# A change to a kernel

A Trainium2 kernel in raw Bass. Each change is traced through the code before it is run; then its result is given, and at the end why.

## The inputs

From the reference program:

~~~python
kernel_name = 'mk_hybrid_d2_jaxref_r8_94bdb5'
~~~

The reference program's inputs, by name, type and shape:

~~~text
L0_attn_a_x: float32 [16, 512, 128]
L0_attn_a_WQ: float32 [128, 128]
L0_attn_a_bQ: float32 [128]
L0_attn_a_WK: float32 [128, 128]
L0_attn_a_bK: float32 [128]
L0_attn_a_WV: float32 [128, 128]
L0_attn_a_bV: float32 [128]
L0_attn_a_WO: float32 [128, 128]
L0_attn_a_bO: float32 [128]
L0_attn_a_rel_pos_table: float32 [511, 16]
L0_attn_b_in_proj_w: float32 [512, 128]
L0_attn_b_conv_w: float32 [256, 4]
L0_attn_b_conv_b: float32 [256]
L0_attn_b_x_proj_w: float32 [40, 256]
L0_attn_b_dt_proj_w: float32 [256, 8]
L0_attn_b_dt_proj_b: float32 [256]
L0_attn_b_A_log: float32 [256, 16]
L0_attn_b_Dp: float32 [256]
L0_attn_b_out_proj_w: float32 [128, 256]
L0_ffn_wf: float32 [128, 128]
L0_ffn_uf: float32 [128, 128]
L0_ffn_bf: float32 [128]
L0_ffn_wi: float32 [128, 128]
L0_ffn_ui: float32 [128, 128]
L0_ffn_bi: float32 [128]
L0_ffn_wc: float32 [128, 128]
L0_ffn_uc: float32 [128, 128]
L0_ffn_bc: float32 [128]
L0_ffn_wo: float32 [128, 128]
L0_ffn_uo: float32 [128, 128]
L0_ffn_bo: float32 [128]
L0_ffn_in_c: float32 [128]
L1_attn_a_Wq: float32 [128, 128]
L1_attn_a_bq: float32 [128]
L1_attn_a_Wl: float32 [128, 32]
L1_attn_a_bl: float32 [32]
L1_attn_a_Wk: float32 [32, 128]
L1_attn_a_bk: float32 [128]
L1_attn_a_Wv: float32 [32, 128]
L1_attn_a_bv: float32 [128]
L1_attn_a_Wo: float32 [128, 128]
L1_attn_a_bo: float32 [128]
L1_attn_b_Wq: float32 [128, 128]
L1_attn_b_Wk: float32 [128, 128]
L1_attn_b_Wv: float32 [128, 128]
L1_attn_b_Wo: float32 [128, 128]
L1_ffn_router_w: float32 [8, 128]
L1_ffn_expert_w1: float32 [8, 512, 128]
L1_ffn_expert_w2: float32 [8, 128, 512]
~~~

## The kernel

This version passes the check below. Parts that the changes do not touch are left out, as marked.

~~~python
import itertools
from contextlib import ExitStack
import concourse.bass as bass
from concourse import mybir
F32 = mybir.dt.float32
BF16 = mybir.dt.bfloat16
I32 = mybir.dt.int32
ds = bass.ds
ALU = mybir.AluOpType
ACT = mybir.ActivationFunctionType
X = mybir.AxisListType.X
P = 128
NB = 16
T = 512
NTOK = NB * T
HEADS, DK = 16, 8
# ... lines 17 to 34 left out
    def sb(self, name, shape, dt=F32):
        return self.ctx.enter_context(self.nc.sbuf_tensor(self.prefix + name, shape, dt))
    def ps(self, name, shape, dt=F32):
        return self.ctx.enter_context(self.nc.psum_tensor(self.prefix + name, shape, dt))
    def sem(self, name):
        self.sems.append(self.nc.alloc_semaphore(self.prefix + name))
        return self.sems[-1]
# ... lines 42 to 45 left out
def load_x(core, x_dram, x, ident, constant_loads):
    D = 4
# ... lines 48 to 54 left out
        turned = ph.sem("turned")
        copied = ph.sem("copied")
        ident_loaded = ph.sem("ident_loaded")
        block = ph.block()
# ... lines 59 to 93 left out
def store_x(core, out_dram, x, ident):
    D = 4
# ... lines 96 to 101 left out
        turned = ph.sem("turned")
        copied = ph.sem("copied")
        stored = [ph.sem(f"stored{u}") for u in range(D)]
        block = ph.block()
# ... lines 106 to 146 left out
        self.square, self.rstd = ph.sb("square", [P, 2, T]), ph.sb("rstd", [P, 2, T])
        self.centred, self.squared = ph.sem("centred"), ph.sem("squared")
        self.var_mm, self.var_read = ph.sem("var_mm"), ph.sem("var_read")
        self.rstd_ready, self.normed = ph.sem("rstd_ready"), ph.sem("normed")
# ... lines 151 to 161 left out
    def squares(self, act, n):
        act.wait_ge(self.centred, n + 1)
        if n >= 2:
            act.wait_ge(self.var_mm, n - 1)
        act.activation(self.square[:, n % 2], self.cen_ps[:, n % self.CB], ACT.Square).then_inc(self.squared, 1)
    def deviation(self, eng, n):
        eng.wait_ge(self.var_mm, n + 1)
        if n >= 2:
            eng.wait_ge(self.normed, n - 1)
        rstd, var = self.rstd[:, n % 2], self.var_ps[:, n % self.VB]
        eng.activation(rstd, var, ACT.Ln, bias=self.w["eps"]).then_inc(self.var_read, 1)
        eng.wait_ge(self.var_read, n + 1)
        eng.activation(rstd, rstd, ACT.Exp, scale=-0.5).then_inc(self.rstd_ready, 1)
# ... lines 175 to 182 left out
        block = ph.block()
# ... lines 184 to 225 left out
        block = ph.block()
# ... lines 227 to 299 left out
E, FFN = 8, 512
# ... lines 301 to 303 left out
R = 256
C = R // P
HB = T // R
BANKS = FC // HB
TILES = (TOPK * NTOK + E * (R - 1)) // R
ROW = P + 2
# ... lines 310 to 313 left out
QT = T // P
WIDE = P + E
RING_ROWS = 2
TABLES = ("home", "nowhere", "region", "earlier", "tri", "ones", "tile_no")
class Routing:
    def __init__(self, ph, x, router, given, norm_w, rows_dram, plan, scratch, empty_now):
# ... lines 320 to 325 left out
        self.nothing = scratch[:, 0:FILLS * C * ROW].rearrange("p (k c f) -> p k c f", c=C, f=ROW)
        self.staged_x = ph.sb("staged_x", [P, T])
        self.turn_w = ph.sb("turn_w", [P, WIDE])
        self.raw = ph.sb("raw", [P, QT, WIDE])
        self.rows = ph.sb("rows", [P, RING_ROWS, TOPK, QT, ROW])
        self.square, self.rstd = ph.sb("square", [P, QT, P]), ph.sb("rstd", [P, QT])
        self.sums = ph.sb("sums", [P, QT])
        self.logits = ph.sb("logits", [P, QT, E])
        self.differ, self.ahead = ph.sb("differ", [P, QT, E, E]), ph.sb("ahead", [P, QT, E, E])
        self.half, self.pairs = ph.sb("half", [P, QT, E, E // 2]), ph.sb("pairs", [P, QT, E, 2])
# ... lines 336 to 344 left out
        self.index = ph.sb("index", [P, RING_ROWS, TOPK, QT], I32)
        self.x_staged, self.raw_read, self.rstd_ready = ph.sem("x_staged"), ph.sem("raw_read"), ph.sem("rstd_ready")
        self.squared, self.lead_ready, self.log_ready = ph.sem("squared"), ph.sem("lead_ready"), ph.sem("log_ready")
        self.parts_ready, self.part_ready = ph.sem("parts_ready"), ph.sem("part_ready")
        self.chosen_ready, self.counted = ph.sem("chosen_ready"), ph.sem("counted")
        self.located, self.marked = ph.sem("located"), ph.sem("marked")
        self.emptied, self.filled = ph.sem("emptied"), ph.sem("filled")
        self.begun, self.planned = ph.sem("begun"), ph.sem("planned")
# ... lines 353 to 359 stand in the diff
        self.tile_begun = ph.sb("tile_begun", [P, TILES, E])
        self.of_tile = [ph.sb(name, [P, TILES]) for name in ("expert", "begin", "start", "beyond", "spare")]
        self.tail = ph.sb("tail", [P, E], I32)
# ... lines 363 to 372 stand in the diff
        pe.wait_ge(self.chosen_ready, m + 1)
        picks = self.chosen[:, :, :].rearrange("p t e -> p (t e)")
        for k, name in enumerate(("tri", "ones")):
            at = COUNTS_AT + QT * E * k
# ... lines 377 to 388 stand in the diff
        then(eng.tensor_scalar(self.differ[:, :, :, :], self.differ[:, :, :, :], 0.0, None, ALU.is_equal))
        then(eng.tensor_tensor(self.differ[:, :, :, :], self.differ[:, :, :, :],
                               self.tables["earlier"].unsqueeze(1).to_broadcast(shape), ALU.mult))
        then(eng.tensor_tensor(self.ahead[:, :, :, :], self.ahead[:, :, :, :], self.differ[:, :, :, :], ALU.add))
        then(eng.tensor_tensor(self.half[:, :, :, :], self.ahead[:, :, :, 0:4], self.ahead[:, :, :, 4:8], ALU.add))
        then(eng.tensor_tensor(self.pairs[:, :, :, :], self.half[:, :, :, 0:2], self.half[:, :, :, 2:4], ALU.add))
        then(eng.tensor_tensor(self.rank[:, :, :], self.pairs[:, :, :, 0], self.pairs[:, :, :, 1], ALU.add))
        for r in range(TOPK):
            then(eng.tensor_scalar(self.is_rank[:, r], self.rank[:, :, :], float(r), None, ALU.is_equal))
        eng.tensor_tensor(self.chosen[:, :, :], self.is_rank[:, 0], self.is_rank[:, 1], ALU.add
                          ).then_inc(self.chosen_ready, 1)
        both = [P, TOPK, QT, E]
        then(eng.tensor_tensor(self.masked[:, :, :, :], self.is_rank[:, :, :, :],
                               self.logits[:, :, :].unsqueeze(1).to_broadcast(both), ALU.mult))
        self.folded(eng, then, self.best)
        if m >= 1:
            eng.wait_ge(self.parts_ready, m)
        eng.tensor_tensor(self.behind[:, :], self.best[:, 1], self.best[:, 0], ALU.subtract).then_inc(self.lead_ready, 1)
    def folded(self, eng, then, out):
# ... lines 408 to 414 stand in the diff
        by = self.rstd[:, :].unsqueeze(2).to_broadcast([P, QT, P])
        for r in range(TOPK):
            eng.tensor_tensor(self.rows[:, u, r, :, 0:P], self.raw[:, :, 0:P], by, ALU.mult).then_inc(self.raw_read, 1)
        eng.tensor_copy(self.rows[:, u, :, :, P + 1].bitcast(I32), self.tables["home"][:, :, QT * m:QT * m + QT]
                        ).then_inc(self.rows_ready, 1)
    def parts(self, eng, m):
        eng.wait_ge(self.log_ready, 2 * m + 2)
        eng.wait_ge(self.lead_ready, m + 1)
        eng.tensor_tensor(self.part_log[:, 1], self.behind[:, :], self.norm_log[:, :], ALU.subtract)
        eng.tensor_scalar(self.part_log[:, 0], self.norm_log[:, :], -1.0, None, ALU.mult).then_inc(self.parts_ready, 1)
    def locate(self, eng, then, m):
        u = m % RING_ROWS
        eng.wait_ge(self.counted, m + 1)
        now, following = self.base[:, m % 2], self.base[:, 1 - m % 2]
        for t in range(QT):
            then(eng.tensor_tensor(now[:, t + 1], now[:, t], self.counts[:, 1, t], ALU.add))
        eng.tensor_copy(following[:, 0], now[:, QT])
        then(eng.tensor_tensor(self.place[:, :, :], self.counts[:, 0], now[:, 0:QT], ALU.add))
        both = [P, TOPK, QT, E]
        then(eng.tensor_tensor(self.masked[:, :, :, :], self.is_rank[:, :, :, :],
                               self.place[:, :, :].unsqueeze(1).to_broadcast(both), ALU.mult))
        self.folded(eng, then, self.slot)
        eng.tensor_copy(self.index[:, u], self.slot[:, :, :]).then_inc(self.located, 1)
        eng.wait_ge(self.part_ready, m + 1)
        eng.wait_ge(self.rows_ready, m + 1)
        eng.tensor_copy(self.rows[:, u, :, :, P], self.part[:, :, :]).then_inc(self.marked, 1)
    def scatter(self, pool, m, at, to):
        u = m % RING_ROWS
        if at == 0:
            pool.wait_ge(self.raw_read, TOPK * m + TOPK)
            pool.wait_ge(self.located, m + 1)
            pool.wait_ge(self.marked, m + 1)
        for k in range(at, to):
            r, t = k // QT, k % QT
            pool.indirect_dma_start(self.rows_dram, bass.IndirectOffsetOnAxis(self.index[:, u, r, t:t + 1], 0),
                                    self.rows[:, u, r, t, :], None).then_inc(self.sent[u], 16)
# ... lines 451 to 472 left out
    def finish(self, dve, then):
        plan, begun, tile_no = self.plan, self.tile_begun, self.tables["tile_no"]
# ... lines 475 to 482 left out
        then(dve.tensor_tensor_scan(out=upto[:, :], data0=self.tables["ones"][:, 0:E], data1=number[:, :], initial=0.0,
                                    op0=ALU.mult, op1=ALU.add))
# ... lines 485 to 502 left out
def run_tiles(core, rows_dram, back_dram, w_dram, ident, plan):
    RAW, WB, YB = 8, 4, 3
    with core.phase() as ph:
        raw = ph.sb("raw", [P, RAW, C, ROW])
# ... lines 507 to 514 left out
        turned, xt_ready = ph.sem("turned"), ph.sem("xt_ready")
# ... lines 516 to 518 left out
        block = ph.block()
# ... lines 520 to 546 left out
        def _(pe):
            def turn(j):
# ... lines 549 to 551 left out
                for c in range(C):
                    mm = pe.transpose(xt_ps[:, j % 2, c * P:(c + 1) * P], raw[:, j % RAW, c, 0:P], ident[:, :])
                mm.then_inc(turned, 1)
            def up(j, f):
# ... lines 556 to 561 left out
                mm = pe.matmul(hid_ps[:, j % HB, k, at:at + R], wb[:, j % WB, f * P:(f + 1) * P], xt[:, j % 2],
# ... lines 563 to 629 left out
def add_back(core, x, back_dram, ident):
    D = 4
# ... lines 632 to 636 left out
        block = ph.block()
# ... lines 638 to 672 left out
def project(core, x, stacks, v_dram, w):
    latent, rotary = "wl" in w, "cos" in w
    C = 32 if latent else P
    PB, XB = 3, 4
    SIDES = 2 if rotary else 1
    VB = 1 if rotary else 2
    with core.phase() as ph:
# ... lines 680 to 683 left out
        parts = ph.sb("parts", [P, 3, 2, PB, T], BF16)
# ... lines 685 to 700 left out
        block = ph.block()
# ... lines 702 to 705 left out
        def _(pe):
            def sides(n):
# ... lines 708 to 725 left out
                for c in range(4):
                    mm = pe.matmul(v_ps[:, n % VB, c * P:(c + 1) * P], src[:, c * P:(c + 1) * P], w["wv"],
# ... lines 728 to 861 left out
def attend(core, x, stacks, v_dram, shift_dram, w, scale, causal, bias=None, routed=None):
# ... lines 863 to 868 left out
    else:
# ... lines 870 to 872 left out
        misc_at = dict(MT=1, OT=3, WO=6, BT=7, RA=6, RB=6)
# ... lines 874 to 876 left out
    place = {c: tile_at[i] + at for i, tile in enumerate(tiles) for at, _, c, _ in tile}
# ... lines 878 to 884 stand in the diff
    def bank(v, g, pair, i, r):
        return (USES_OF_GROUP * (4 * v + g) + 2 * NTILE * pair + 2 * i + r) % RING
    with core.phase() as ph:
# ... lines 888 to 901 left out
        o_ps, misc = ph.ps("o_ps", [P, T]), ph.ps("misc", [P, T])
# ... lines 903 to 917 left out
        rt = Routing(ph, x, *routed) if routed else None
        shift_ready = ph.sem("shift_ready")
        inverted = ph.sem("inverted")
        block = ph.block()
# ... lines 922 to 932 left out
        def use_no(b, g, what):
            if isinstance(b, int) and b == 0:
                return LEAD + FIRST.index((g, what))
            if isinstance(b, int) and b == 1:
                return LEAD + len(FIRST) + SECOND.index((g, what))
            uses = LAST if isinstance(b, int) and b == NB - 1 else USES
            return LEAD + len(FIRST) + len(SECOND) + len(USES) * (b - 2) + uses.index((g, what))
        def end_use(what):
            return END_USE + ENDING.index(what)
# ... lines 942 to 946 left out
        def _(sp):
# ... lines 948 to 971 left out
            def store_m(no, b, k):
                bb, g = spread(b, k)
                sp.wait_ge(misc_read, no + 1)
# ... lines 975 to 985 left out
            def step(b, g):
# ... lines 987 to 995 left out
                if exists(b, g + 2):
                    store_m(use_no(b, g, "MT"), b, g + 2)
            if rt:
                rt.load(sp)
            for b in range(2):
                for g in range(4):
# ... lines 1002 to 1008 stand in the diff
                step(TO, g)
# ... lines 1010 to 1017 left out
        def _(pool):
# ... lines 1019 to 1024 left out
            pool.sem_inc(v_ready, 2)
            def values(b, g):
                n = 4 * b + g
                pool.wait_ge(v_loaded[g % 2], 16 * (2 * b + g // 2) + 16)
                pool.wait_ge(pv_mm, n + 1)
                pool.tensor_tensor(v_st[:, g % 2, :, :, 0:DK], v_raw[:, g % 2], ones[:, :, :, :], ALU.mult
                                   ).then_inc(v_ready, 1)
# ... lines 1032 to 1036 left out
            no = [0]
            def then(ins):
                no[0] += 1
                ins.then_inc(rt.pool_step, 1)
                pool.wait_ge(rt.pool_step, no[0])
            def stage_x(m, added, read):
                pool.wait_ge(misc_read, added + 1)
                if read is not None:
                    pool.wait_ge(misc_mm, read + 1)
                pool.tensor_copy(rt.staged_x[:, :], x[:, T * m:T * m + T]).then_inc(rt.x_staged, 1)
            rt.empty_rows(pool)
            for b in range(NB):
                values(b, 0)
                if b >= 3:
# ... lines 1051 to 1071 stand in the diff
                pool.wait_ge(rt.sent[u], 16 * TOPK * QT * (NB // RING_ROWS))
        @block.tensor
        def _(pe):
            pe.sem_inc(pv_mm, 2)
            pe.wait_ge(zeroed, 4)
            def scores_s(b, v, k, pair, i):
# ... lines 1078 to 1082 left out
                for at, width, c in s_tiles[i]:
                    for r in range(2):
                        rows = slice(HALF * r, HALF * r + ROWS)
                        mm = pe.matmul(s_ps[:, banks[r], at:at + width], s_q[rows, g % 2, pair, c * P:(c + 1) * P],
                                       s_k[rows, g % 2, pair, 0:width], start=True, stop=True)
                mm.then_inc(s_mm, 1)
# ... lines 1089 to 1100 left out
            def scores_t(b, v, g, pair, i):
# ... lines 1102 to 1106 left out
                for piece, (at, width, c, first) in enumerate(tiles[i]):
                    last = piece == len(tiles[i]) - 1
                    masked = causal and bias is None and first == c * P
                    parts = 3 if bias is not None and i not in ADDED else 0
                    out = [t_ps[:, banks[r], at:at + width] for r in range(2)]
                    for r in range(2):
                        rows = slice(HALF * r, HALF * r + ROWS + SHIFT_ROWS)
                        mm = pe.matmul(out[r], t_k[rows, g % 2, pair, c * P:(c + 1) * P],
# ... lines 1115 to 1118 left out
                    for q in range(parts):
                        for k in range(2):
                            for r in range(2):
                                rows = slice(HALF * r, HALF * r + HALF)
                                done = q == 2 and k == 1
                                mm = pe.matmul(out[r], bias["flip"][rows, k],
# ... lines 1125 to 1128 left out
                    for k in range(2 if masked else 0):
                        for r in range(2):
                            rows = slice(HALF * r, HALF * r + HALF)
                            mm = pe.matmul(out[r][:, 0:P], w["ident16"][rows, k], w["mask_t"][rows, k],
                                           start=False, stop=(k == 1))
                            if last and k == 1:
                                mm.then_inc(t_mm, 1)
            def pv(b, k, c, at, to):
# ... lines 1137 to 1142 left out
                for j in range(4):
                    mm = pe.matmul(o_ps[32 * j:32 * j + 32, at:to], v_st[:, g % 2, c, j, :],
                                   probs[:, g % 2, j, place[c] + at - first:place[c] + to - first],
                                   start=(c == 0 and at == 0), stop=(c == 3 and to == T))
                if c == 3 and to == T:
                    mm.then_inc(pv_mm, 1)
            def use(no):
                pe.wait_ge(misc_read, no)
# ... lines 1151 to 1157 left out
            def ot(no, b, k):
                use(no)
                pe.wait_ge(evacuated, 1 + 4 * b + k + 1)
                for c in range(4):
                    mm = pe.transpose(misc[:, c * P:(c + 1) * P], o_sb[:, c * P:(c + 1) * P], w["ident"])
                mm.then_inc(misc_mm, 1)
            def bt(no):
                use(no)
                for c in range(4):
                    mm = pe.transpose(misc[:, c * P:(c + 1) * P], o_n[:, c].rearrange("p h d -> p (h d)"), w["ident"])
                mm.then_inc(misc_mm, 1)
            def wo(no):
                use(no)
# ... lines 1171 to 1179 stand in the diff
                for pair, i in itertools.product(range(2), range(NTILE)):
                    scores_s(0, 0, k, pair, i)
                if k:
                    mt(PREPARED + k - 1, 0, k - 1)
            def step(b, v, g):
                started = 4 * b + g if isinstance(b, int) else 99
                for pair, i in itertools.product(range(2), range(NTILE)):
# ... lines 1187 to 1200 left out
                    if rt and at == misc_at["RB"] and g == 0 and started >= 8:
                        routed_half(use_no(b, g, "RB"), b - 2, 1).then_inc(misc_mm, 1)
                    if rt and at == misc_at["RA"] and g == 3 and started >= 4:
                        mm = routed_half(use_no(b, g, "RA"), b - 1, 0)
                        if started >= 8:
                            mm = rt.count(pe, misc, b - 2)
                        mm.then_inc(misc_mm, 1)
# ... lines 1208 to 1214 stand in the diff
            for g in range(4):
                step(TO, TO, g)
            if rt:
                routed_half(end_use("RB"), NB - 2, 1).then_inc(misc_mm, 1)
# ... lines 1219 to 1225 left out
            if rt:
                routed_half(end_use("RA"), NB - 1, 0)
                rt.count(pe, misc, NB - 2).then_inc(misc_mm, 1)
                routed_half(end_use("RB15"), NB - 1, 1).then_inc(misc_mm, 1)
                use(end_use("CN"))
                rt.count(pe, misc, NB - 1).then_inc(misc_mm, 1)
        @block.scalar
        def _(act):
            act.sem_inc(evacuated, 1)
            def take_half(no, m, half):
# ... lines 1236 to 1241 stand in the diff
                act.wait_ge(misc_mm, no + 1)
                if not (isinstance(m, int) and m == 0):
                    act.wait_ge(rt.located, m)
                ins = act.activation(rt.counts[:, :, :, :].rearrange("p k t e -> p (k t e)"),
                                     misc[:, COUNTS_AT:COUNTS_AT + 2 * QT * E], ACT.Copy)
                ins.then_inc(rt.counted, 1)
# ... lines 1248 to 1266 stand in the diff
                act.wait_ge(rt.parts_ready, m + 1)
                if not (isinstance(m, int) and m == 0):
                    act.wait_ge(rt.marked, m)
                act.activation(rt.part[:, :, :], rt.part_log[:, :, :], ACT.Exp).then_inc(rt.part_ready, 1)
            if rt:
                act.activation(rt.turn_w[:, 0:P], rt.norm_w["centre"], ACT.Copy)
                act.wait_ge(misc_mm, 1)
                act.activation(rt.turn_w[:, P:WIDE], misc[:, 0:E], ACT.Copy).then_inc(misc_read, 1)
            def evacuate(b, k, before):
# ... lines 1276 to 1278 left out
                act.activation(o_sb[:, :], o_ps[:, :], ACT.Copy).then_inc(evacuated, 1)
            def step(b, v, g):
                started = 4 * b + g if isinstance(b, int) else 99
                for pair, i, r in itertools.product(range(2), range(NTILE), range(2)):
# ... lines 1283 to 1292 left out
                    if first and started >= 2:
                        before = None
                        if started >= 3:
                            before = use_no(b, g - 1, "OT") if g else use_no(b - 1, 3, "OT")
# ... lines 1297 to 1334 stand in the diff
        def _(dve):
            dve.sem_inc(s_read, RING)
            def maxima(b, v, k, pair, i):
                bb, g = spread(b, k)
                dve.wait_ge(s_mm, 2 * NTILE * (4 * bb + g) + NTILE * pair + i + 1)
                if causal:
                    dve.sem_inc(s_seen, 1)
# ... lines 1342 to 1365 left out
            def shift_high(no, b, k):
                bb, g = spread(b, k)
                n = 4 * bb + g
                dve.wait_ge(misc_mm, no + 1)
# ... lines 1370 to 1388 left out
            def gather(no):
                dve.wait_ge(misc_mm, no + 1)
                dve.tensor_copy(o_cat[:, :], misc[:, :]).then_inc(misc_read, 1)
            def add(no, b):
                dve.wait_ge(misc_mm, no + 1)
# ... lines 1394 to 1401 left out
            def step(b, v, g):
                started = 4 * b + g if isinstance(b, int) else 99
                for pair, i in itertools.product(range(2), range(NTILE)):
# ... lines 1405 to 1417 left out
                    if at == misc_at["WO"] and g == 2 and started >= 4:
                        add(use_no(b, g, "WO"), b - 1)
                    if at == misc_at["BT"] and g == 1 and started >= 4:
                        gather(use_no(b, g, "BT"))
# ... lines 1422 to 1428 stand in the diff
            for g in range(4):
                step(TO, TO, g)
            for k in (2, 3):
                sums_inverted(end_use(f"OT{k}"))
                divide(NB - 1, k)
            gather(end_use("BT"))
            add(end_use("WO"), NB - 1)
            if rt:
                no = [0]
                def then(ins):
# ... lines 1439 to 1451 stand in the diff
STATE, RANK, TAPS = 16, 8, 4
BC = 2 * STATE
KINDS = 6
REL = T + P
def relative_bias(core, rel, rel_back, rel_dram, whole_dram, t_bias, t_whole, s_bias, flip16):
    with core.phase() as ph:
        raw, rest = ph.sb("raw", [HEADS, 2, REL]), ph.sb("rest", [HEADS, REL])
# ... lines 1459 to 1463 left out
        turned = ph.sem("turned")
# ... lines 1465 to 1468 left out
        block = ph.block()
        @block.sync
        def _(sp):
            sp.dma_start(raw[:, 0], rel).then_inc(loaded, 16)
            sp.dma_start(raw[:, 1], rel_back).then_inc(loaded, 16)
            sp.wait_ge(made, 9)
            sp.dma_start(rel_dram.ap().rearrange("r h i -> h r i"), part[:, :, :]).then_inc(stored, 16)
            sp.dma_start(whole_dram.ap(), raw[:, 0]).then_inc(stored, 16)
# ... lines 1477 to 1482 left out
            for r, dst in enumerate(t_bias):
                for half, k in itertools.product(range(2), range(2)):
                    src = bass.AP(tensor=rel_dram, offset=(r * HEADS + half) * REL + P // 2 * k,
                                  ap=[[1, P // 2], [2 * REL, HEADS // 2], [1, dst.shape[-1]]])
                    sp.dma_start(dst[P // 2 * half:P // 2 * half + P // 2, k], src).then_inc(windows, 16)
# ... lines 1488 to 1528 left out
def mamba_in(core, xn, mamba_dram, bc_dram, w):
    OB = 3
    with core.phase() as ph:
# ... lines 1532 to 1548 left out
        block = ph.block()
# ... lines 1550 to 1553 left out
        def _(pe):
# ... lines 1555 to 1564 left out
            def dbl_of(n):
                if n >= 1:
                    pe.wait_ge(rest_ready, n)
                for h in range(2):
                    pe.wait_ge(xc_ready, 2 * n + h + 1)
                    mm = pe.matmul(dbl_ps[0:BC + RANK, :], w["x_w"][:, h], out[:, n % OB, h],
# ... lines 1571 to 1684 left out
def mamba_scan(core, x, mamba_dram, bc_dram, w):
    R = 4
    RS = 4
    RP = 2
    RA = 2
    RB = 8
    AHEAD = 4
    COPIED = 2
# ... lines 1693 to 1698 stand in the diff
        rate = ph.sb("rate", [P, 2, STATE])
        small = ph.sb("small", [P, 2, T])
# ... lines 1701 to 1703 left out
        b_sb = ph.sb("b_sb", [P, RB, T])
        skip_w = ph.sb("skip_w", [P, 2, P])
# ... lines 1706 to 1711 stand in the diff
        out_ps = b_ps
        loaded = [ph.sem(f"loaded{u}") for u in range(2)]
# ... lines 1714 to 1718 left out
        dt_ready = ph.sem("dt_ready")
        dtx_ready = ph.sem("dtx_ready")
# ... lines 1721 to 1726 stand in the diff
        prod_ready = ph.sem("prod_ready")
        acc_mm = ph.sem("acc_mm")
        skip_ready = ph.sem("skip_ready")
        gated_ready = ph.sem("gated_ready")
# ... lines 1731 to 1736 stand in the diff
        def _(sp):
            def load(b, u):
# ... lines 1739 to 1754 left out
        def _(pe):
            pe.sem_inc(acc_mm, 2 * RP)
            pe.sem_inc(out_mm, 1)
            def inputs_loaded(b, u):
                pe.wait_ge(loaded[u], 32 * (b // 2) + 32 if isinstance(b, int) else 16 * (b - u) + 32)
            def broadcast_b(b, u, n):
                if n == 0:
                    inputs_loaded(b, u)
                pe.wait_ge(b_ready, STATE * b + n + 1)
                pe.matmul(b_ps[:, :], w["select"][:, n], bc[:, u], start=True, stop=True).then_inc(b_mm, 1)
            def broadcast_c(b, u, n):
# ... lines 1766 to 1771 stand in the diff
                pe.wait_ge(gated_ready, 2 + 2 * b + 2)
                pe.wait_ge(added, b + 1)
                pe.wait_ge(b_ready, 1 + (STATE * (b + 1) + OUT_AT + AHEAD + 1 if follows else STATE * (b + 1)))
                for h in range(2):
                    mm = pe.matmul(out_ps[:, :], w["out_w"][:, h], gated[:, h], start=(h == 0), stop=(h == 1))
                mm.then_inc(out_mm, 1)
            def sums(b, n, first):
                m = STATE * b + n
                pe.wait_ge(prod_ready, RS + m + 1)
# ... lines 1781 to 1786 stand in the diff
                if n + AHEAD < STATE:
                    broadcast_b(b, u, n + AHEAD)
                elif not last:
                    broadcast_b(b + 1, 1 - u, n + AHEAD - STATE)
# ... lines 1791 to 1822 left out
        def _(act):
            act.preload_act_table_set("natural_log_exp_and_others")
            act.sem_inc(b_ready, 1)
            def copy_b(b, n):
                m = STATE * b + n
# ... lines 1828 to 1833 stand in the diff
                act.wait_ge(dt_ready, 2 * b + h + 1)
                act.activation(small[:, h], inp[:, u, 4 + h], ACT.Abs).then_inc(soft, 1)
# ... lines 1836 to 1848 left out
            def sequence(b, u, last=False):
                for n in range(STATE):
                    m = STATE * b + n
                    act.wait_ge(scanned, R + m - RA + 1)
                    for h in range(2):
                        if n == 0:
# ... lines 1855 to 1860 stand in the diff
                        copy_b(b + 1, n + COPIED - STATE)
                    if last:
# ... lines 1863 to 1889 left out
            with act.Fori(0, NB // 2 - 1) as i:
# ... lines 1891 to 1893 left out
            sequence(NB - 1, 1, last=True)
# ... lines 1895 to 1900 stand in the diff
                    pool.tensor_tensor(lost[:, h], small[:, h], lost[:, h], ALU.add).then_inc(mended, 1)
                for h in range(2):
                    pool.wait_ge(soft, 1 + 6 * b + 3 * h + 3)
                    pool.wait_ge(mended, 4 * b + h + 1)
                    pool.tensor_tensor(log1[:, h], log1[:, h], lost[:, h], ALU.add).then_inc(mended, 1)
            def scale_input(b, u):
# ... lines 1907 to 1912 stand in the diff
                    pool.wait_ge(b_ready, 1 + m + 1)
                    pool.wait_ge(scanned, m + 1)
                    for h in range(2):
                        if n == 0:
# ... lines 1917 to 1922 stand in the diff
                        scale_input(b + 1, 1 - u)
# ... lines 1924 to 1933 left out
        def _(dve):
            dve.sem_inc(scanned, R)
            dve.sem_inc(prod_ready, RS)
            dve.sem_inc(gated_ready, 2)
            dve.sem_inc(added, 1)
            dve.sem_inc(dt_ready, 2)
            dve.wait_ge(soft, 1)
            dve.tensor_scalar(rate[:, :, :], rate[:, :, :], -1.0, None, ALU.mult).then_inc(rate_ready, 1)
            dve.memset(da[:, :, T:T + 1], 0.0).then_inc(rate_ready, 1)
            for h in range(2):
                dve.tensor_scalar(skip_w[:, h], w["ident"], w["d"][:, h:h + 1], None, ALU.mult).then_inc(skip_ready, 1)
# ... lines 1945 to 1949 left out
            def scan(b, n):
                m = STATE * b + n
# ... lines 1952 to 1957 stand in the diff
                m = STATE * b + n
# ... lines 1959 to 1964 stand in the diff
            def gate(b, u):
                for h in range(2):
                    dve.wait_ge(acc_mm, 2 * RP + 2 * STATE * b + 2 * STATE - 1 + h)
                    dve.wait_ge(out_mm, b + 1)
                    dve.tensor_tensor(gated[:, h], y_ps[:, h], inp[:, u, 2 + h], ALU.mult).then_inc(gated_ready, 1)
# ... lines 1970 to 2000 left out
def program(nc, a, out, phases=PHASES):
    with ExitStack() as ctx:
        core = Core(nc, ctx)
        def sb(name, shape, dt=F32):
            return ctx.enter_context(nc.sbuf_tensor(name, shape, dt))
# ... lines 2006 to 2015 left out
        v_dram = nc.dram_tensor("values", [NB, P, 4, 4, 32], F32).ap()
# ... lines 2017 to 2030 left out
        for name in phases:
# ... lines 2032 to 2045 left out
            elif name == "attn_a0":
# ... lines 2047 to 2053 left out
                with core.phase() as ph:
                    parts = ph.sb("bias_parts", [P, 3, 2, HEADS // 2, 3 * T // 4], BF16)
# ... lines 2056 to 2074 left out
            elif name == "attn_b1":
                with core.phase() as ph:
                    bv, cos, sin = ph.sb("bv", [P, 4 * P]), ph.sb("cos", [P, T]), ph.sb("sin", [P, T])
                    turned = ph.sb("turned", [P, 2, P])
# ... lines 2079 to 2085 left out
def load_once(core, loads, zero=None, turn=None):
    with core.phase() as ph:
        loaded, made = ph.sem("loaded"), ph.sem("made")
        block = ph.block()
# ... lines 2090 to 2187 left out
~~~

## The check

Each version is built for the chip and then run in the instruction-level simulator with its race detector on. The run must end, and the outputs must be finite and agree with the reference within bounds. A version can fail by a data race, a semaphore race, a deadlock, NaN or inf, wrong values, a read of memory that it has not written, or a refusal by the build. The simulator fills memory that was never written with NaN and refuses most reads of bytes that still belong to an earlier tile. The race detector takes semaphore waits and drains, with what follows from them, as order. Queue order serves between TensorE's matmuls and transposes, except in the row-tile case below; on another engine it does not order a compute instruction's write after an earlier compute instruction's read, whatever the distance. It also counts as data races, when nothing orders them, two engines on one PSUM bank and 32-partition quadrant, reads included; two matmuls from different row tiles of one tiling mode into one bank and quadrant; and two Pool instructions in which different Q7 cores both read or both write the same 16 partitions, the cores being counted from each operand's start partition. A wait on an engine's compute instruction covers its earlier compute instructions. Most reads of SBUF or PSUM bytes last written under another tensor's name are refused, padding included.

## Change 1, to the kernel above

~~~diff
--- before.py
+++ after.py
@@ -353,7 +353,7 @@
         self.tail_ready = ph.sem("tail_ready")
         self.pool_step, self.dve_step = ph.sem("pool_step"), ph.sem("dve_step")
         self.sent = [ph.sem(f"sent{u}") for u in range(RING_ROWS)]
-        self.rows_ready = ph.sem("rows_ready")
+        self.rows_ready, self.logits_ready = ph.sem("rows_ready"), ph.sem("logits_ready")
         count, whole, number = ph.sb("count", [P, E]), ph.sb("whole", [P, E], I32), ph.sb("number", [P, E])
         upto, first = ph.sb("upto", [P, E]), ph.sb("first", [P, E])
         self.of_expert = (count, whole, number, upto, first)
@@ -363,10 +363,10 @@
     def load(self, sp):
         for table, source in self.loads:
             sp.dma_start(table, source).then_inc(self.loaded, 16)
-    def turned(self, pe, misc, half):
+    def turned(self, pe, misc, half, block):
         for j in range(2):
             c = 2 * half + j
-            mm = pe.matmul(misc[:, WIDE * j:WIDE * j + WIDE], self.staged_x[:, c * P:(c + 1) * P], self.turn_w[:, :],
+            mm = pe.matmul(misc[:, WIDE * j:WIDE * j + WIDE], block[:, c * P:(c + 1) * P], self.turn_w[:, :],
                            start=True, stop=True)
         return mm
     def count(self, pe, misc, m):
@@ -377,12 +377,10 @@
             mm = pe.matmul(misc[:, at:at + QT * E], self.tables[name], picks, start=True, stop=True)
         return mm
     def choose(self, eng, then, m):
-        eng.wait_ge(self.rstd_ready, m + 1)
+        eng.wait_ge(self.logits_ready, m + 1)
         if m >= 1:
             eng.wait_ge(self.counted, m)
         shape = [P, QT, E, E]
-        then(eng.tensor_tensor(self.logits[:, :, :], self.raw[:, :, P:WIDE],
-                               self.rstd[:, :].unsqueeze(2).to_broadcast([P, QT, E]), ALU.mult))
         then(eng.tensor_tensor(self.differ[:, :, :, :], self.logits[:, :, :].unsqueeze(2).to_broadcast(shape),
                                self.logits[:, :, :].unsqueeze(3).to_broadcast(shape), ALU.subtract))
         then(eng.tensor_scalar(self.ahead[:, :, :, :], self.differ[:, :, :, :], 0.0, None, ALU.is_gt))
@@ -408,7 +406,11 @@
         then(eng.tensor_tensor(self.masked4[:, :, :, :], self.masked[:, :, :, 0:4], self.masked[:, :, :, 4:8], ALU.add))
         then(eng.tensor_tensor(self.masked2[:, :, :, :], self.masked4[:, :, :, 0:2], self.masked4[:, :, :, 2:4], ALU.add))
         then(eng.tensor_tensor(out[:, :, :], self.masked2[:, :, :, 0], self.masked2[:, :, :, 1], ALU.add))
-    def scale_rows(self, eng, then, m):
+    def scale_logits(self, eng, m):
+        eng.wait_ge(self.rstd_ready, m + 1)
+        eng.tensor_tensor(self.logits[:, :, :], self.raw[:, :, P:WIDE],
+                          self.rstd[:, :].unsqueeze(2).to_broadcast([P, QT, E]), ALU.mult).then_inc(self.logits_ready, 1)
+    def scale_rows(self, eng, m):
         u = m % RING_ROWS
         if m >= RING_ROWS:
             eng.wait_ge(self.sent[u], 16 * TOPK * QT * (m // RING_ROWS))
@@ -878,7 +880,7 @@
     RING = 3
     USES_OF_GROUP = 4 * NTILE
     UNROLL = 1 if USES_OF_GROUP % RING == 0 else RING
-    FROM, TO = (2 if UNROLL == 1 and routed else UNROLL), NB - 1
+    FROM, TO = (3 if routed else UNROLL), NB - 1
     GROUPS = 4 * NB
     HALF = P // 2
     ADDED = (0,) if bias is not None else ()
@@ -1002,7 +1004,7 @@
                     step(b, g)
             if rt:
                 rt.fill_spares(sp)
-            with sp.Fori(2, TO) as b:
+            for b in range(2, TO):
                 for g in range(4):
                     step(b, g)
             for g in range(4):
@@ -1051,21 +1053,26 @@
                     rt.locate(pool, then, b - 3)
                     rt.scatter(pool, b - 3, 0, 4)
                 values(b, 1)
+                if b >= 3:
+                    rt.scatter(pool, b - 3, 4, 8)
+                if b >= 2:
+                    rt.scale_logits(pool, b - 2)
+                    rt.scale_rows(pool, b - 2)
+                values(b, 2)
                 if b >= 2:
                     rt.choose(pool, then, b - 2)
-                values(b, 2)
-                if b >= 2:
-                    rt.scale_rows(pool, then, b - 2)
-                    rt.parts(pool, b - 2)
-                if b >= 3:
-                    rt.scatter(pool, b - 3, 4, 8)
                 values(b, 3)
                 if b >= 1:
                     stage_x(b - 1, use_no(b, 2, "WO"), use_no(b, 0, "RB") if b >= 2 else None)
+                if b >= 2:
+                    rt.parts(pool, b - 2)
             rt.locate(pool, then, NB - 3)
-            pool.sem_inc(rt.begun, 1)
+            rt.scale_logits(pool, NB - 2)
+            rt.choose(pool, then, NB - 2)
             rt.scatter(pool, NB - 3, 0, 8)
-            stage_x(NB - 1, end_use("WO"), end_use("RB"))
+            rt.parts(pool, NB - 2)
+            rt.scale_rows(pool, NB - 2)
+            rt.locate(pool, then, NB - 2)
             rt.scatter(pool, NB - 2, 0, 8)
             rt.scatter(pool, NB - 1, 0, 8)
             for u in range(RING_ROWS):
@@ -1171,9 +1178,10 @@
                 pe.matmul(misc[:, :], w["wo"], o_cat[:, :], start=True, stop=True).then_inc(misc_mm, 1)
             def routed_half(no, m, half):
                 use(no)
-                if half == 0:
+                if half == 0 and not (isinstance(m, int) and m == NB - 1):
                     pe.wait_ge(rt.x_staged, m + 1)
-                return rt.turned(pe, misc, half)
+                block = x[:, T * m:T * m + T] if isinstance(m, int) and m == NB - 1 else rt.staged_x
+                return rt.turned(pe, misc, half, block)
             if rt:
                 pe.matmul(misc[:, 0:E], rt.norm_w["centre"], rt.router, start=True, stop=True).then_inc(misc_mm, 1)
             for k in range(3):
@@ -1208,7 +1216,7 @@
             for b in range(FROM):
                 for g in range(4):
                     step(b, b, g)
-            with pe.Fori(0, (TO - FROM) // UNROLL) as turn:
+            for turn in range((TO - FROM) // UNROLL):
                 for u in range(UNROLL):
                     for g in range(4):
                         step(UNROLL * turn + (FROM + u), FROM + u, g)
@@ -1236,6 +1244,7 @@
                 act.wait_ge(misc_mm, no + 1)
                 if half == 0 and not (isinstance(m, int) and m == 0):
                     act.wait_ge(rt.raw_read, TOPK * m)
+                    act.wait_ge(rt.logits_ready, m)
                 act.activation(rt.raw[:, 2 * half:2 * half + 2], misc[:, 0:2 * WIDE].rearrange("p (t f) -> p t f", f=WIDE),
                                ACT.Copy).then_inc(misc_read, 1)
             def take_counts(no, m, alone):
@@ -1248,19 +1257,23 @@
                 if alone:
                     act.wait_ge(rt.counted, m + 1)
                     act.sem_inc(misc_read, 1)
-            def deviation(no, m):
+            def squares(no, m, t):
                 act.wait_ge(misc_read, no + 1)
-                for t in range(QT):
-                    act.activation(rt.square[:, t], rt.raw[:, t, 0:P], ACT.Square, accum_out=rt.sums[:, t:t + 1]
-                                   ).then_inc(rt.squared, 1)
+                if not (isinstance(m, int) and m == 0):
+                    act.wait_ge(rt.rstd_ready, m)
+                act.activation(rt.square[:, t], rt.raw[:, t, 0:P], ACT.Square, accum_out=rt.sums[:, t:t + 1]
+                               ).then_inc(rt.squared, 1)
+            def sums_log(m):
                 act.wait_ge(rt.squared, (QT + 1) * m + QT)
                 act.activation(rt.sums[:, :], rt.sums[:, :], ACT.Ln, bias=rt.norm_w["eps"], scale=1.0 / P
                                ).then_inc(rt.squared, 1)
+            def deviation(m):
                 act.wait_ge(rt.squared, (QT + 1) * m + QT + 1)
                 act.activation(rt.rstd[:, :], rt.sums[:, :], ACT.Exp, scale=-0.5).then_inc(rt.rstd_ready, 1)
-            def logs(m):
+            def lead_exp(m):
                 act.wait_ge(rt.lead_ready, m + 1)
                 act.activation(rt.norm_log[:, :], rt.behind[:, :], ACT.Exp).then_inc(rt.log_ready, 1)
+            def lead_log(m):
                 act.wait_ge(rt.log_ready, 2 * m + 1)
                 act.activation(rt.norm_log[:, :], rt.norm_log[:, :], ACT.Ln, bias=w["one"]).then_inc(rt.log_ready, 1)
             def take_parts(m):
@@ -1297,38 +1310,61 @@
                         evacuate(b, g - 2, before) if g >= 2 else evacuate(b - 1, g + 2, before)
                     at = NTILE * pair + i
                     if rt and r == 1 and started >= 4:
+                        if g == 0 and at < 2 and started >= 8:
+                            squares(use_no(b - 1, 3, "RA"), b - 2, at)
+                        if g == 0 and at == 2 and started >= 12:
+                            take_parts(b - 3)
                         if at == misc_at["RB"] and g == 0 and started >= 8:
                             take_half(use_no(b, g, "RB"), b - 2, 1)
-                            deviation(use_no(b, g, "RB"), b - 2)
-                        if at == 3 and g == 2 and started >= 8:
-                            logs(b - 2)
+                        if g == 1 and at < 2 and started >= 8:
+                            squares(use_no(b, 0, "RB"), b - 2, 2 + at)
+                        if g == 1 and at == 2 and started >= 8:
+                            sums_log(b - 2)
+                        if g == 1 and at == 3 and started >= 8:
+                            deviation(b - 2)
+                        if g == 3 and at == 3 and started >= 8:
+                            lead_exp(b - 2)
+                        if g == 3 and at == 4 and started >= 8:
+                            lead_log(b - 2)
                         if at == misc_at["RA"] and g == 3:
                             if started >= 8:
-                                take_parts(b - 2)
                                 take_counts(use_no(b, g, "RA"), b - 2, 0)
                             take_half(use_no(b, g, "RA"), b - 1, 0)
             for b in range(FROM):
                 for g in range(4):
                     step(b, b, g)
-            with act.Fori(0, (TO - FROM) // UNROLL) as turn:
+            for turn in range((TO - FROM) // UNROLL):
                 for u in range(UNROLL):
                     for g in range(4):
                         step(UNROLL * turn + (FROM + u), FROM + u, g)
             for g in range(4):
                 step(TO, TO, g)
             if rt:
+                take_parts(NB - 3)
+                for t in range(2):
+                    squares(use_no(NB - 1, 3, "RA"), NB - 2, t)
                 take_half(end_use("RB"), NB - 2, 1)
-                deviation(end_use("RB"), NB - 2)
+                for t in range(2, QT):
+                    squares(end_use("RB"), NB - 2, t)
+                sums_log(NB - 2)
+                deviation(NB - 2)
             evacuate(NB - 1, 2, use_no(NB - 1, 3, "OT"))
             evacuate(NB - 1, 3, end_use("OT2"))
             if rt:
-                logs(NB - 2)
+                lead_exp(NB - 2)
+                lead_log(NB - 2)
                 take_parts(NB - 2)
                 take_counts(end_use("RA"), NB - 2, 0)
                 take_half(end_use("RA"), NB - 1, 0)
+                for t in range(2):
+                    squares(end_use("RA"), NB - 1, t)
                 take_half(end_use("RB15"), NB - 1, 1)
-                deviation(end_use("RB15"), NB - 1)
-                logs(NB - 1)
+                for t in range(2, QT):
+                    squares(end_use("RB15"), NB - 1, t)
+                sums_log(NB - 1)
+                deviation(NB - 1)
+                lead_exp(NB - 1)
+                lead_log(NB - 1)
                 take_parts(NB - 1)
                 take_counts(end_use("CN"), NB - 1, 1)
         @block.vector
@@ -1422,7 +1458,7 @@
             for b in range(FROM):
                 for g in range(4):
                     step(b, b, g)
-            with dve.Fori(0, (TO - FROM) // UNROLL) as turn:
+            for turn in range((TO - FROM) // UNROLL):
                 for u in range(UNROLL):
                     for g in range(4):
                         step(UNROLL * turn + (FROM + u), FROM + u, g)
@@ -1439,13 +1475,10 @@
                     no[0] += 1
                     ins.then_inc(rt.dve_step, 1)
                     dve.wait_ge(rt.dve_step, no[0])
-                dve.wait_ge(rt.begun, 2)
-                rt.choose(dve, then, NB - 2)
-                rt.scale_rows(dve, then, NB - 2)
-                rt.parts(dve, NB - 2)
-                rt.locate(dve, then, NB - 2)
+                dve.wait_ge(rt.marked, NB - 1)
+                rt.scale_logits(dve, NB - 1)
                 rt.choose(dve, then, NB - 1)
-                rt.scale_rows(dve, then, NB - 1)
+                rt.scale_rows(dve, NB - 1)
                 rt.parts(dve, NB - 1)
                 rt.locate(dve, then, NB - 1)
                 rt.finish(dve, then)
@@ -1693,6 +1726,7 @@
     AT = 4
     SKIP_AT = (9, 11)
     OUT_AT = 4
+    POOLED = (1, 3, 5, 7, 9)
     with core.phase() as ph:
         inp = ph.sb("inp", [P, 2, KINDS, T])
         bc = ph.sb("bc", [3 * BC, 2, T], BF16)
@@ -1706,6 +1740,7 @@
         dbx = ph.sb("dbx", [P, R, 2 * T])
         state, prod = ph.sb("state", [P, RS, 2 * T]), ph.sb("prod", [P, RP, 2 * T])
         gated = ph.sb("gated", [P, 2, T])
+        c_sb = ph.sb("c_sb", [P, 2, T])
         da = ph.ps("da", [P, RA, 2 * T])
         b_ps, c_ps = ph.ps("b_ps", [P, T]), ph.ps("c_ps", [P, T])
         y_ps = ph.ps("y_ps", [P, 2, T])
@@ -1721,6 +1756,8 @@
         b_mm = ph.sem("b_mm")
         b_ready = ph.sem("b_ready")
         c_mm = ph.sem("c_mm")
+        c_copied = ph.sem("c_copied")
+        pooled = ph.sem("pooled")
         da_ready = ph.sem("da_ready")
         dbx_ready = ph.sem("dbx_ready")
         scanned = ph.sem("scanned")
@@ -1731,6 +1768,8 @@
         out_mm = ph.sem("out_mm")
         added = ph.sem("added")
         block = ph.block()
+        def pool_no(b, n):
+            return len(POOLED) * b + POOLED.index(n)
         def half(h):
             return slice(h * T, h * T + T)
         @block.sync
@@ -1766,6 +1805,8 @@
                 if n == 0:
                     inputs_loaded(b, u)
                 pe.wait_ge(prod_ready, RS + STATE * b + n)
+                if n - 1 in POOLED:
+                    pe.wait_ge(c_copied, pool_no(b, n - 1) + 1)
                 pe.matmul(c_ps[:, :], w["select"][:, STATE + n], bc[:, u], start=True, stop=True
                           ).then_inc(c_mm, 1)
             def outward(b, follows=True):
@@ -1781,6 +1822,8 @@
                 for h in range(2):
                     if n == 0 and not first:
                         pe.wait_ge(gated_ready, 2 * b + h + 1)
+                    if h == 1 and n in POOLED:
+                        pe.wait_ge(pooled, 2 + pool_no(b, n) + 1)
                     pe.matmul(y_ps[:, h], w["ident"], prod[:, n % RP, half(h)], start=(n == 0), stop=(n == STATE - 1)
                               ).then_inc(acc_mm, 1)
             def next_b(b, u, n, last):
@@ -1828,6 +1871,11 @@
                 act.wait_ge(b_mm, m + 1)
                 act.wait_ge(dbx_ready, 2 * m + 2)
                 act.activation(b_sb[:, n % RB], b_ps[:, :], ACT.Copy).then_inc(b_ready, 1)
+            def copy_c(b, n):
+                m = STATE * b + n
+                act.wait_ge(c_mm, m + 1)
+                act.wait_ge(pooled, 2 + pool_no(b, n) - (n != POOLED[0]))
+                act.activation(c_sb[:, POOLED.index(n) % 2], c_ps[:, :], ACT.Copy).then_inc(c_copied, 1)
             act.activation(rate[:, :, :], w["a_log"], ACT.Exp).then_inc(soft, 1)
             def magnitude(b, u, h):
                 act.wait_ge(loaded[u], 32 * (b // 2) + 32 if isinstance(b, int) else 16 * (b - u) + 32)
@@ -1855,6 +1903,8 @@
                             act.wait_ge(dt_ready, 2 + 2 * b + h + 1)
                         act.activation(da[:, n % RA, h * T + h:h * T + T], dt[:, u, h, h:T], ACT.Exp,
                                        scale=rate[:, h, n:n + 1]).then_inc(da_ready, 1)
+                    if n - 2 in POOLED:
+                        copy_c(b, n - 2)
                     if n + COPIED < STATE:
                         copy_b(b, n + COPIED)
                     elif not last:
@@ -1895,6 +1945,7 @@
         @block.gpsimd
         def _(pool):
             pool.sem_inc(dbx_ready, 2 * RB)
+            pool.sem_inc(pooled, 2)
             def mend(b):
                 for h in range(2):
                     pool.wait_ge(back, 4 * b + 2 * h + 2)
@@ -1907,6 +1958,13 @@
                 for h in range(2):
                     pool.wait_ge(dt_ready, 2 + 2 * b + h + 1)
                     pool.tensor_tensor(dtx[:, u, h], dt[:, u, h], inp[:, u, h], ALU.mult).then_inc(dtx_ready, 1)
+            def times_c(b, n):
+                m = STATE * b + n
+                pool.wait_ge(scanned, R + m + 1)
+                pool.wait_ge(c_copied, pool_no(b, n) + 1)
+                pool.wait_ge(acc_mm, 2 * m + 2)
+                pool.tensor_tensor(prod[:, n % RP, half(1)], state[:, n % RS, half(1)],
+                                   c_sb[:, POOLED.index(n) % 2], ALU.mult).then_inc(pooled, 1)
             def sequence(b, u, last=False):
                 for n in range(STATE):
                     m = STATE * b + n
@@ -1917,6 +1975,8 @@
                             pool.wait_ge(dtx_ready, 2 * b + h + 1)
                         pool.tensor_tensor(dbx[:, n % R, half(h)], dtx[:, u, h], b_sb[:, n % RB], ALU.mult
                                            ).then_inc(dbx_ready, 1)
+                    if n - 2 in POOLED:
+                        times_c(b, n - 2)
                     if n == AT + 7 and not last:
                         mend(b + 1)
                     if n == AT + 10 and not last:
@@ -1952,6 +2012,8 @@
                 dve.wait_ge(da_ready, 2 * m + 2)
                 dve.wait_ge(dbx_ready, 2 * RB + 2 * m + 2)
                 dve.wait_ge(prod_ready, m + 1)
+                if n - RS in POOLED:
+                    dve.wait_ge(pooled, 2 + pool_no(b, n - RS) + 1)
                 dve.tensor_tensor_scan(out=state[:, n % RS], data0=da[:, n % RA], data1=dbx[:, n % R], initial=0.0,
                                        op0=ALU.mult, op1=ALU.add).then_inc(scanned, 1)
             def times_c(b, n):
@@ -1959,6 +2021,10 @@
                 dve.wait_ge(scanned, R + m + 1)
                 dve.wait_ge(c_mm, m + 1)
                 dve.wait_ge(acc_mm, 2 * m + 2)
+                if n in POOLED:
+                    dve.tensor_tensor(prod[:, n % RP, half(0)], state[:, n % RS, half(0)], c_ps[:, :], ALU.mult
+                                      ).then_inc(prod_ready, 1)
+                    return
                 dve.tensor_tensor(prod[:, n % RP].rearrange("p (h t) -> p h t", h=2),
                                   state[:, n % RS].rearrange("p (h t) -> p h t", h=2),
                                   c_ps[:, :].unsqueeze(1).to_broadcast([P, 2, T]), ALU.mult).then_inc(prod_ready, 1)
~~~

### Trace

1. Hunks in order.
- Routing: new semaphore `logits_ready`. `turned` takes a `block`. The logits product moves from `choose` to `scale_logits`. `scale_rows` loses `then`.
- `attend`: `FROM` becomes 3 when routed. The `Fori` loops of SP, PE, ACT and DVE become Python ranges.
- Pool order per block: `scatter` 4..8, `scale_logits`, `scale_rows`, `choose`, `stage_x`, `parts`. The tail keeps block 14 on Pool, and `begun` is no longer raised there.
- PE: `routed_half` for m=15 reads `x` directly.
- ACT: `deviation` splits into `squares`, `sums_log` and `deviation`. `logs` splits into `lead_exp` and `lead_log`. `take_parts` moves one block later.
- DVE tail: only block 15, after `marked` reaches 15.
- `mamba_scan`: `POOLED = (1,3,5,7,9)`, `c_sb` [P,2,T] in SBUF, semaphores `c_copied` and `pooled`. ACT `copy_c` reads `c_ps`. Pool `times_c` writes half 1 of `prod`. DVE keeps half 0 at those n. PE and the DVE scan gain waits.

2. Trip counts. TO=15 and FROM=3 leave 12 trips, divisible by UNROLL 1 or 3. SP covers 2..14 and then TO. `use_no` with integer b=2..14 picks `USES` by the same formula. Nothing lost.

3. Is `raw` overwritten before `scale_logits` reads it? `take_half(.., m, 0)` waits `raw_read >= 2m` and now `logits_ready >= m`. For m=15 that is 30 and 15, both raised by Pool's tail. The `logits` write for m+1 follows `choose(m)`, whose reads of `logits` each end in `then`. DVE's write for 15 follows `dve.wait_ge(rt.marked, NB - 1)`, raised by Pool's `locate(14)` after its `choose(14)`. Closed.

4. `rstd` and `sums`. `squares(m)` waits `rstd_ready >= m`, so the Exp that reads `sums` is over. `deviation(m)` rewrites `rstd` after `take_half(m, 0)`, whose two waits cover `scale_rows(m-1)` and `scale_logits(m-1)`. `sums_log` waits 5m+4, which is four squares past the 5m earlier increments. Closed.

5. `part_log`. `parts(m)` must follow `take_parts(m-1)`. It waits `log_ready >= 2m+2`, raised by `lead_log(m)` at g=3 of block m+2. ACT issues `take_parts(m-1)` at g=0 of that block, and a wait covers earlier instructions. In the tail, `take_parts(13)` precedes `lead_log(14)` and `take_parts(14)` precedes `lead_log(15)`. The in-loop calls run from m=0 at b=3 to m=12 at b=15, so each m occurs once. `behind` is rewritten only after `parts_ready >= m`. Closed.

6. Could the tail deadlock? Pool `locate(13)` needs counts of 13 (block 15, g=3) and part 13 (first in ACT's tail). `scale_logits(14)` needs `deviation(14)`. `choose(14)` needs `counted >= 14`. `parts(14)` needs `lead_log(14)`. `scale_rows(14)` waits `sent[0] >= 896`, met by scatters 0,2,..,12. `locate(14)` needs `counted >= 15`: `take_counts(14)` follows `take_parts(14)` on ACT and needs `located >= 14`, given by `locate(13)`. DVE `scale_rows(15)` waits `sent[1] >= 896`, met by scatters 1..13. Each wait has an earlier source. In the loop, `stage_x(b-1)` comes before `parts(b-2)`, so the RA matmul is not held by `parts`. Closed.

7. PE reads x of block 15 directly. The removed `x_staged` wait stood on the WO use. `use(no)` waits `misc_read >= no`, which covers the `add` if RA follows WO in `ENDING`, a list left out. The former `stage_x(NB-1)` waited WO and its result fed RA, so RA cannot be the earlier use: PE would have blocked before issuing WO. Closed. The other user of `begun` is left out.

8. `c_sb` slots. `copy_c` waits `pooled >= 2+5b+i-(i != 0)`. For i=0 all five earlier products of block b-1 are over, including i=4 in slot 0. For i=1 slot 1 was last used by i=3 of b-1, already covered. For i=4, 2+5b+3 covers i=2. `c_sb` is written by ACT before Pool's `c_copied` wait passes. Operands of Pool are all SBUF, which is legal. Closed.

9. `state` and `prod`. Scan n=5 reuses slot 1 and waits `pooled` for n=1; likewise 7, 9, 11, 13. Pool writes half 1 of `prod` after `acc_mm >= 2m+2`, and PE's h=1 sum waits `pooled`. The halves are disjoint between Pool and DVE. Closed.

10. `c_ps` has one bank. PE's `broadcast_c(n+1)` waits `prod_ready` and `c_copied(n)`, so the write waits for both readers. Are the two readers ordered with each other? ACT: `act.wait_ge(c_mm, m + 1)`, a `pooled` wait, then a read of `c_ps`. DVE: waits on `scanned`, `c_mm` and `acc_mm`, then `dve.tensor_tensor(prod[...half(0)], state[...], c_ps[:, :]...)`. Neither names the other's semaphore.

11. Indirect order from DVE to ACT, at b=0, n=1, m=1. `copy_c(0,1)` is issued in ACT step 3, after `scanned >= 4+3-2+1 = 6`, meaning scans 0 and 1 are over. DVE's `times_c(1)` itself waits `scanned >= 6`, so it comes after scan 1 and is not covered. The last `copy_b` before it, of index 4, waits `b_mm >= 5`. That broadcast belongs to PE's `next_b` at n=0, which does not need product 1. `c_mm >= 2` needs product 0 only. The `pooled` wait is met by its initial 2. ACT is not ordered after DVE's read.

12. Order from ACT to DVE. `times_c(1)` needs `acc_mm >= 4`, the initial value. Scans issued before it could bring order: scan 2 waits `da_ready` of index 2, and scan 3 that of index 3, which ACT issues just before `copy_c(0,1)`. Only scan 4's `da`, in ACT step 4, lies after the copy. So the reads are ordered only if DVE runs scan n+3 before `times_c(n)`. The DVE sequence is left out. PE's broadcast of b(m+4) appears paired with step m, so such a lag would leave no slack, and a short lag fits the other constants better. With a lag of 0, 1 or 2 nothing orders the pair. The Trainium skill's page on PSUM says that a ScalarE read against a VectorE read of the same bank and quadrant is a collision. The check counts it as a data race.

13. Could the new waits deadlock? `broadcast_c(n+1)` waits for a copy in ACT step n+2, which needs scan n and b(n+3), the latter broadcast at PE step n-1. Pool's product needs `c_copied` and older sums. Both are available. Closed.

14. Weighing. The routing rework closes at each printed wait. `c_ps` has two readers on different engines, both released by `c_mm >= m+1`, with no printed edge between them. Only the hidden DVE lag could order them. A PSUM bank data race in `mamba_scan` at n=1 of block 0 is the likely first failure.

Verdict before the run: it fails with a data race (chance of passing: 30 in 100).

### Result

The version failed with a data race.

~~~text
PsumBankConflict: PSUM bank conflict (core 0): Activation READ(p12_c_ps) and the earlier DVE READ(p12_c_ps) both use PSUM bank 5, partitions 0-31, and nothing orders them: the earlier instruction is DVE instruction #2986 and engine Activation is only synchronized with DVE instructions through #2984.
Prior Instruction I-22770 : DVE TensorTensor wait:S[p12_acc_mm]>=4 out=[dt.float32@p12_prod_set+1024:[[2048, 128], [1, 512]]] in=[dt.float32@p12_state_set+1024:[[4096, 128], [1, 512]], dt.float32@p12_c_ps_set:[[512, 128], [1, 512]]] op=AluOpType.mult  update:S[p12_prod_ready]++1
Current Instruction I-21187 : ACT Activation wait:S[p12_pooled]>=R[Activation_tmp_21184] out=[dt.float32@p12_c_sb_set:[[1024, 128], [1, 512]]] in=[dt.float32@p12_c_ps_set:[[512, 128], [1, 512]], 0, 1, 0] func=ActivationFunctionType.Copy  update:S[p12_c_copied]++1
~~~

## Trying a fix

Steps 10 to 12 found it: at block 0, n=1, ACT's `c_sb` copy (I-21187) and DVE's product (I-22770, #2986) read PSUM bank 5; ACT knows DVE through #2984. `copy_c` must wait `prod_ready >= RS + m + 1`; making DVE wait instead would hold its products behind ACT.

~~~diff
--- before.py
+++ after.py
@@ -1875,4 +1875,5 @@
                 m = STATE * b + n
                 act.wait_ge(c_mm, m + 1)
+                act.wait_ge(prod_ready, RS + m + 1)
                 act.wait_ge(pooled, 2 + pool_no(b, n) - (n != POOLED[0]))
                 act.activation(c_sb[:, POOLED.index(n) % 2], c_ps[:, :], ACT.Copy).then_inc(c_copied, 1)
~~~

`prod_ready` starts at `RS` and rises once per product, so the wait covers product m; PE's `c_copied` wait keeps later products behind the copy. The new risk is a deadlock in the hidden DVE order. ACT issues `da` of n+2 before this copy, so a lag up to two scans is fed, and the race itself rules out three. The left-out place of the DVE add and faults in later code remain. Chance of passing: 82 in 100.

The patched version passed the check.

The run confirms that the added `prod_ready` wait orders ACT's copy after DVE's product and that the left-out DVE order makes no deadlock of it; it was not run on a chip. The patch cures the fault at all five pooled n. It gives up the overlap of the two reads: ACT's later work, and Pool's product through `c_copied`, now wait for DVE's half. No other printed place needs the same mend.

## Why change 1 failed

The rule that decides the case is that two engines on one PSUM bank and 32-partition quadrant conflict, reads included. The check states it, and the message shows it. Before the change ACT had no `copy_c`, so among the printed lines DVE was the sole reader of `c_ps`, and PE's `prod_ready` wait was protection enough.

A run on a chip would suffer if the reads overlap: the Trainium skill's PSUM page measured ScalarE-read with VectorE-read raising `PSUM_COLLISION` and mostly returning wrong data.

The trace in hindsight. The verdict before the run was right. Steps 10 to 12 decided it, and their recount holds. Step 12 rested on a guess about the left-out DVE sequence, "a short lag fits the other constants better". The result settles that doubt, since the pair at n=1 of block 0 is unordered. Step 7 inferred the left-out `ENDING` order. The patched version passed the check with one wait added, so the routing rework and the other new `mamba_scan` waits drew no objection there.

To carry over. When a change gives a PSUM bank a second reader on another engine, look for an order by waits, direct or through other engines, between the two readers as well as between each reader and the next write, because two engines reading one bank and quadrant together conflict.
